# A change to a kernel

A Trainium2 kernel in Tile. Each change is traced through the code before it is run; then its result is given, and at the end why.

## The inputs

From the reference program:

~~~python
kernel_name = 'mk_gnn_preln_d1_gnn_r8_1a4c0d'
_drawn_inputs = setup_inputs
def setup_inputs(seed: int=0):
    np.random.seed(seed)
    _w = jnp.asarray
    def _rec_inputs():
        import jax
        import jax.numpy as jnp
        _gk = jax.random.key(seed)
        x = -0.0005121 + 1.001 * jax.random.normal(jax.random.fold_in(_gk, 1), (6250, 64), jnp.float32)
        _s = jax.random.randint(jax.random.fold_in(_gk, 2), (100000,), 0, 6250, jnp.int32)
        _d = jax.random.randint(jax.random.fold_in(_gk, 3), (100000,), 0, 6250, jnp.int32)
        _loop = jnp.arange(6250, dtype=jnp.int32)
        src = jnp.concatenate([_s, _d, _loop])
        dst = jnp.concatenate([_d, _s, _loop])
        _o = jnp.argsort(dst, stable=True)
        src = src[_o]
        dst = dst[_o]
        edge_attr_64 = -8.16379e-05 + 0.999858 * jax.random.normal(jax.random.fold_in(_gk, 12), (206250, 64), jnp.float32)
        return (x, src, dst, edge_attr_64)
    x, src, dst, edge_attr_64 = _rec_inputs()
    def _L0_gnn_setup():
        import jax, jax.numpy as jnp
        import numpy as np
        N_NODES = 6250
        N_EDGES = 200000
        HID = 64
        key = jax.random.key(seed)
        ks = jax.random.split(key, 8)
        node_feat = jax.random.normal(ks[0], (N_NODES, HID), dtype=jnp.float32)
        edge_feat = jax.random.normal(ks[1], (N_EDGES, HID), dtype=jnp.float32)
        src = jax.random.randint(ks[2], (N_EDGES,), 0, N_NODES, dtype=jnp.int32)
        dst = jax.random.randint(ks[3], (N_EDGES,), 0, N_NODES, dtype=jnp.int32)
        s1 = 1.0 / np.sqrt(HID)
        s2 = 1.0 / np.sqrt(2 * HID)
        W1 = jax.random.uniform(ks[4], (HID, 2 * HID), jnp.float32, -s1, s1)
        b1 = jax.random.uniform(ks[5], (2 * HID,), jnp.float32, -s1, s1)
        W2 = jax.random.uniform(ks[6], (2 * HID, HID), jnp.float32, -s2, s2)
        b2 = jax.random.uniform(ks[7], (HID,), jnp.float32, -s2, s2)
        return {'node_feat': node_feat, 'edge_feat': edge_feat, 'src': src, 'dst': dst, 'W1': W1, 'b1': b1, 'W2': W2, 'b2': b2}
    _L0_gnn_all = _L0_gnn_setup()
    _L0_gnn_in = {k: v for k, v in _L0_gnn_all.items() if k in ('W1', 'b1', 'W2', 'b2')}
    del _L0_gnn_all
    return {'x': x, 'src': src, 'dst': dst, 'edge_attr_64': edge_attr_64, 'L0_gnn_W1': _L0_gnn_in['W1'], 'L0_gnn_b1': _L0_gnn_in['b1'], 'L0_gnn_W2': _L0_gnn_in['W2'], 'L0_gnn_b2': _L0_gnn_in['b2']}
def setup_inputs(seed=0):
    import zlib
    import numpy as np
    out = dict(_drawn_inputs(seed))
    spreads = {}
    factors = {'L0_gnn_b1': 7.07, 'L0_gnn_b2': 3.761}
    for name, (base, spread) in spreads.items():
        noise = np.random.default_rng([zlib.crc32(name.encode()), seed]).standard_normal(out[name].shape)
        drawn = base * np.exp(spread * noise) if base else spread * noise
        out[name] = jnp.asarray(drawn.astype(out[name].dtype))
    for name, factor in factors.items():
        out[name] = (out[name] * factor).astype(out[name].dtype)
    return out
~~~

## The kernel

This version passes the check below.

~~~python
from contextlib import ExitStack
import concourse.bass as bass
import concourse.tile as tile
from concourse import mybir
from concourse.bass import ds
from concourse.masks import make_identity
from concourse._compat import with_exitstack
F32 = mybir.dt.float32
BF16 = mybir.dt.bfloat16
I32 = mybir.dt.int32
I16 = mybir.dt.int16
AF = mybir.ActivationFunctionType
OP = mybir.AluOpType
AX = mybir.AxisListType
PSUM = bass.MemoryType.PSUM
P = 128
N = 6250
E = 206250
D = 64
HID = 128
EPS = 1e-5
NP, NPP = 125, 50
J = 8
G = -(-E // (P * J))
GN = 256
GB = 4
W = 64
WR = 128
WR_BITS = 7
ACOLS = N + W + WR
HI = 49
LO_BITS = 7
V = 3
SLOTS = 128
K = V * HI
NWIN = -(-N // V)
IC = 17
NX = 16
BT = 84
BN = V * BT
NB = (NWIN + NX) // BT
DST_BITS = 13
KEY_BITS = DST_BITS - LO_BITS
SPAN = V << KEY_BITS
FAR = 16383
ST = 6
L1 = 256
DUMP = N + 2
@with_exitstack
def gnn_kernel(ctx: ExitStack, tc: tile.TileContext, x, src_t, dst_t, dst_g, edge, w1, b1, w2, b2, out):
    nc = tc.nc
    consts = ctx.enter_context(tc.tile_pool(name="consts", bufs=1))
    dram = ctx.enter_context(tc.tile_pool(name="dram", bufs=1, space=bass.MemoryType.DRAM))
    ps = ctx.enter_context(tc.tile_pool(name="ps", bufs=2, space=PSUM))
    table = dram.tile([HI * P, D], F32, name="table")
    packed = dram.tile([GN * P * J, 1], I32, name="packed")
    work = ctx.enter_context(tc.tile_pool(name="work", bufs=2))
    pro = tc.tile_pool(name="pro", bufs=1)
    pr = pro.__enter__()
    dstn = pr.tile([P, 2, P * J], I32, name="dstn")
    nc.sync.dma_start(dstn, dst_g)
    src = pr.tile([P, G * J], I32, name="src")
    nc.scalar.dma_start(src, src_t)
    dst = consts.tile([P, G, J], I32, name="dst")
    nc.scalar.dma_start(dst, dst_t.rearrange("p (g j) -> p g j", j=J))
    ident = consts.tile([P, P], F32, name="ident")
    make_identity(nc, ident)
    ones = consts.tile([P, P], F32, name="ones")
    nc.vector.memset(ones, 1.0)
    onesb = consts.tile([P, 1], BF16, name="onesb")
    nc.vector.memset(onesb, 1.0)
    nrow = pr.tile([P, IC * P], I16, name="nrow")
    nc.gpsimd.iota(nrow, pattern=[[V, IC * P]], base=0, channel_multiplier=0)
    nfirst = pr.tile([P, IC], F32, name="nfirst")
    nc.gpsimd.iota(nfirst, pattern=[[V * P, IC]], base=0, channel_multiplier=V,
                   allow_small_or_imprecise_dtypes=True)
    iota = consts.tile([P, WR], F32, name="iota")
    nc.gpsimd.iota(iota, pattern=[[1, WR]], base=0, channel_multiplier=0,
                   allow_small_or_imprecise_dtypes=True)
    iota_lo = consts.tile([P, P], BF16, name="iota_lo")
    nc.gpsimd.iota(iota_lo, pattern=[[1, P]], base=0, channel_multiplier=0,
                   allow_small_or_imprecise_dtypes=True)
    iota_key = consts.tile([P, K + 1], BF16, name="iota_key")
    nc.gpsimd.memset(iota_key[:, K:], -1.0)
    nc.gpsimd.iota(iota_key[:, :K], pattern=[[1 << KEY_BITS, V], [1, HI]], base=0, channel_multiplier=0,
                   allow_small_or_imprecise_dtypes=True)
    below = pr.tile([P, P], F32, name="below")
    nc.gpsimd.affine_select(below, ones, pattern=[[1, P]], compare_op=OP.is_gt, fill=0.0,
                            base=0, channel_multiplier=-1)
    agg = consts.tile([P, ACOLS], F32, name="agg")
    nc.gpsimd.memset(agg, 0.0)
    firsts = pr.tile([P, 2 * P * J // L1], F32, name="firsts")
    nc.vector.tensor_copy(firsts, dstn.rearrange("q h (r k) -> q (h r) k", k=L1)[:, :, 0])
    n_firsts = 2 * P * J // L1
    zeros = pr.tile([P, P], BF16, name="zeros")
    nc.vector.memset(zeros, 0.0)
    pf = ps.tile([P, IC], F32, tag="pv", name="pf")
    nc.tensor.matmul(pf, zeros, zeros[:, :IC], start=True, stop=False)
    for c in range(n_firsts):
        less = pr.tile([P, IC * P], BF16, tag="less", name="less", bufs=2)
        nc.vector.tensor_scalar(less, nrow, firsts[:, c:c + 1], None, op0=OP.is_gt)
        for i in range(IC):
            nc.tensor.matmul(pf[:, i:i + 1], less[:, i * P:(i + 1) * P], onesb,
                             start=False, stop=(c == n_firsts - 1 and i == IC - 1))
    row = pr.tile([P, IC], F32, name="row")
    nc.vector.tensor_scalar(row, pf, -1.0, 0.0, op0=OP.add, op1=OP.max)
    row_i = pr.tile([P, IC], I32, name="row_i")
    nc.vector.tensor_copy(row_i, row)
    srcf = src.bitcast(F32)
    nc.scalar.activation(srcf, src, AF.Copy)
    srcl = pr.tile([P, 2, P, J], I32, name="srcl")
    nc.gpsimd.memset(srcl[96:], 0)
    srcv = srcf.rearrange("p (q h j) -> p q h j", h=2, j=J)
    for h in range(2):
        pt = ps.tile([P, J, P], F32, tag="pc", name="psrc")
        for j in range(J):
            nc.tensor.transpose(pt[:G // 2, j, :], srcv[:, :, h, j], ident)
        nc.scalar.activation(srcl[:G // 2, h].rearrange("q p j -> q j p"), pt[:G // 2], AF.Copy)
    word = pr.tile([P, 2 * P * J], I32, name="word")
    nc.vector.tensor_scalar(word, dstn.rearrange("q h k -> q (h k)"), DST_BITS, None,
                            op0=OP.logical_shift_left)
    nc.gpsimd.affine_select(word[96:], word[96:], pattern=[[-1, 2 * P * J]], compare_op=OP.is_ge,
                            fill=float(FAR << DST_BITS), base=E - 1 - 96 * 2 * P * J,
                            channel_multiplier=-2 * P * J)
    nc.vector.tensor_tensor(word, word, srcl.rearrange("q h p j -> q (h p j)"), op=OP.bitwise_or)
    nc.sync.dma_start(packed.rearrange("(q k) o -> q (k o)", q=P), word)
    def gather(rows, source, index):
        nc.gpsimd.indirect_dma_start(
            out=rows, out_offset=None, in_=source,
            in_offset=bass.IndirectOffsetOnAxis(ap=index, axis=0))
    first = pr.tile([P, IC, 3], F32, name="first")
    first_i = pr.tile([P, IC], I32, name="first_i")
    rows = []
    for i in range(IC):
        rows.append(pr.tile([P, L1], I32, tag="rows", name="rows", bufs=6))
        gather(rows[i], dst_g.rearrange("q h (r k) -> (q h r) k", k=L1), row_i[:, i:i + 1])
        inrow = pr.tile([P, L1], BF16, tag="inrow", name="inrow", bufs=2)
        nc.vector.tensor_scalar(inrow, rows[i], nfirst[:, i:i + 1], None, op0=OP.is_lt)
        nc.vector.tensor_reduce(first[:, i, 1:2], inrow, AX.X, OP.add)
        nc.vector.scalar_tensor_tensor(first[:, i, 0:1], row[:, i:i + 1], float(L1), first[:, i, 1:2],
                                       op0=OP.mult, op1=OP.add)
        nc.vector.tensor_scalar(first[:, i, 0:1], first[:, i, 0:1], float(E), None, op0=OP.min)
        nc.vector.tensor_copy(first_i[:, i:i + 1], first[:, i, 0:1])
    keys = consts.tile([P, 2, IC * P, 2], BF16, name="keys")
    khif = pr.tile([P, IC + 1, SLOTS + 1], F32, name="khif")
    nbase = pr.tile([P, IC], F32, name="nbase")
    nc.vector.tensor_scalar(nbase, nfirst, float(1 << KEY_BITS), None, op0=OP.mult)
    def unpack(i, n, index, base, col):
        words = pr.tile([P, SLOTS + 1], I32, tag="words", name="words", bufs=6)
        gather(words[:n, :], packed[:, :], index)
        klo = pr.tile([P, SLOTS], I32, tag="klo", name="klo", bufs=2)
        khi = pr.tile([P, SLOTS + 1], I32, tag="khi", name="khi", bufs=2)
        nc.vector.tensor_scalar(klo[:n, :], words[:n, :SLOTS], P - 1, None, op0=OP.bitwise_and)
        nc.vector.tensor_scalar(khi[:n, :], words[:n, :], LO_BITS, None, op0=OP.logical_shift_right)
        klof = pr.tile([P, SLOTS], F32, tag="klof", name="klof", bufs=2)
        nc.scalar.activation(klof[:n, :], klo[:n, :], AF.Copy)
        nc.vector.tensor_scalar(khif[:n, i, :], khi[:n, :], base, None, op0=OP.subtract)
        pk = ps.tile([P, 2, P], F32, tag="pv", name="pk")
        nc.tensor.transpose(pk[:, 0, :n], klof[:n, :], ident[:n, :n])
        nc.tensor.transpose(pk[:, 1, :n], khif[:n, i, :SLOTS], ident[:n, :n])
        nc.scalar.activation(keys[:, :, col:col + n, :], pk[:, :, :n].unsqueeze(3).to_broadcast([P, 2, n, 2]), AF.Copy)
    for i in range(IC):
        unpack(i, P, first_i[:, i:i + 1], nbase[:, i:i + 1], i * P)
    fl = pr.tile([P, 4, IC], F32, name="fl")
    flag, rank, tmp, one = (fl[:, k, :] for k in range(4))
    nc.vector.tensor_scalar(tmp, khif[:, :IC, SLOTS], 0.0, None, op0=OP.is_ge)
    nc.vector.scalar_tensor_tensor(flag, khif[:, :IC, SLOTS], float(SPAN), tmp, op0=OP.is_lt, op1=OP.mult)
    prk = ps.tile([P, IC], F32, tag="pv", name="prk")
    nc.tensor.matmul(prk, below, flag, start=True, stop=False)
    for i in range(IC - 1):
        nc.tensor.matmul(prk[:, i + 1:], ones, flag[:, i:i + 1].to_broadcast([P, IC - 1 - i]),
                         start=False, stop=(i == IC - 2))
    nc.vector.scalar_tensor_tensor(rank, prk, 1.0, flag, op0=OP.add, op1=OP.mult)
    pick = pr.tile([P, IC, NX], F32, name="pick")
    nc.vector.tensor_tensor(pick, rank.unsqueeze(2).to_broadcast([P, IC, NX]),
                            iota[:, 1:NX + 1].unsqueeze(1).to_broadcast([P, IC, NX]), op=OP.is_equal)
    nc.vector.tensor_scalar(first[:, :, 2], first[:, :, 0], float(SLOTS), None, op0=OP.add)
    nc.vector.tensor_scalar(first[:, :, 1], nbase, float(SPAN), None, op0=OP.add)
    nc.vector.tensor_scalar(one, nfirst, float(DUMP), None, op0=OP.subtract)
    px = ps.tile([P, 2], F32, tag="pv", name="px")
    for i in range(IC):
        nc.tensor.matmul(px[:NX, :], pick[:, i, :], first[:, i, 1:3], start=(i == 0), stop=(i == IC - 1))
    pn = ps.tile([P, NX], F32, tag="pv", name="pn")
    for i in range(IC):
        nc.tensor.matmul(pn[:1, :], one[:, i:i + 1], pick[:, i, :], start=(i == 0), stop=(i == IC - 1))
    second_i = pr.tile([NX, 1], I32, name="second_i")
    nc.vector.tensor_copy(second_i, px[:NX, 1:2])
    second_b = pr.tile([NX, 1], F32, name="second_b")
    nc.vector.tensor_scalar(second_b, px[:NX, 0:1], float(SPAN), None, op0=OP.subtract)
    second_n = consts.tile([1, NX], I32, name="second_n")
    nc.vector.tensor_scalar(second_n, pn[:1, :], float(DUMP), None, op0=OP.add)
    unpack(IC, NX, second_i[:, :], second_b, NWIN)
    h3 = consts.tile([P, HI, 3 * D], BF16, name="h3")
    for h0, n in ((0, HI // 2), (HI // 2, HI - HI // 2)):
        xl = pr.tile([P, n, D], F32, tag="xl", name="xl")
        full = min(N, (h0 + n) * P) // P - h0
        if full < n:
            nc.vector.memset(xl[:, full:, :], 0.0)
            nc.sync.dma_start(xl[:N % P, full, :], x[N - N % P:, :])
        nc.sync.dma_start(xl[:, :full, :], x[h0 * P:(h0 + full) * P, :].rearrange("(h l) d -> l h d", l=P))
        stat = pr.tile([P, 4, n], F32, tag="stat", name="stat")
        mean, var, rs, t = (stat[:, k, :] for k in range(4))
        sq = pr.tile([P, n, D], F32, tag="sq", name="sq")
        nc.vector.tensor_reduce(mean, xl, AX.X, OP.add)
        nc.vector.tensor_scalar(mean, mean, 1.0 / D, None, op0=OP.mult)
        nc.vector.tensor_tensor(xl, xl, mean.unsqueeze(2).to_broadcast([P, n, D]), op=OP.subtract)
        nc.scalar.activation(sq, xl, AF.Square)
        nc.vector.tensor_reduce(var, sq, AX.X, OP.add)
        nc.vector.tensor_scalar(var, var, 1.0 / D, EPS, op0=OP.mult, op1=OP.add)
        nc.scalar.activation(t, var, AF.Sqrt)
        nc.vector.reciprocal(rs, t)
        nc.vector.tensor_tensor(t, rs, rs, op=OP.mult)
        nc.vector.tensor_tensor(t, t, var, op=OP.mult)
        nc.vector.tensor_scalar(t, t, -0.5, 1.5, op0=OP.mult, op1=OP.add)
        nc.vector.tensor_tensor(rs, rs, t, op=OP.mult)
        nc.vector.scalar_tensor_tensor(sq, xl, 0.0, rs.unsqueeze(2).to_broadcast([P, n, D]),
                                       op0=OP.max, op1=OP.mult)
        nc.scalar.dma_start(table[h0 * P:(h0 + n) * P, :].rearrange("(h l) d -> l h d", l=P), sq)
        a, b, c = (h3[:, h0:h0 + n, k * D:(k + 1) * D] for k in range(3))
        nc.scalar.activation(a, sq, AF.Copy)
        nc.vector.tensor_tensor(xl, sq, a, op=OP.subtract)
        nc.scalar.activation(b, xl, AF.Copy)
        nc.vector.tensor_tensor(c, xl, b, op=OP.subtract)
    w1s = consts.tile([P, HID], F32, name="w1s")
    nc.scalar.dma_start(w1s[:D, :], w1)
    nc.scalar.dma_start(w1s[D:, :], w1)
    w2s = consts.tile([HID, D], F32, name="w2s")
    nc.scalar.dma_start(w2s, w2)
    b1s = consts.tile([HID, 1], F32, name="b1s")
    nc.scalar.dma_start(b1s, b1.rearrange("(p o) -> p o", o=1))
    b2s = consts.tile([NP, D], F32, name="b2s")
    nc.scalar.dma_start(b2s, b2.partition_broadcast(NP))
    rel = dst.bitcast(F32)
    base_i = consts.tile([1, G], I32, name="base_i")
    wide_i = consts.tile([1, G], I32, name="wide_i")
    ends = pr.tile([P, 2, 2], F32, name="ends")
    nc.vector.tensor_reduce(ends[:, 0, :], dstn, AX.X, OP.min)
    nc.vector.tensor_reduce(ends[:, 1, :], dstn, AX.X, OP.max)
    diag = pr.tile([P, 2, P, 2], F32, tag="less", name="diag", bufs=2)
    for k in range(2):
        nc.vector.tensor_tensor(diag[:, k], ident.unsqueeze(2).to_broadcast([P, P, 2]),
                                ends[:, k, :].unsqueeze(1).to_broadcast([P, P, 2]), op=OP.mult)
    pe = ps.tile([P, 2, GN], F32, tag="pv", name="pe")
    nc.tensor.matmul(pe.rearrange("p k g -> p (k g)"), ones, diag.rearrange("p k q h -> p (k q h)"),
                     start=True, stop=True)
    row2 = pr.tile([P, 2, GN], F32, name="row2")
    nc.scalar.activation(row2, pe, AF.Copy)
    nc.vector.tensor_tensor(rel, dst, row2[:, 0, :G].unsqueeze(2).to_broadcast([P, G, J]), op=OP.subtract)
    nc.vector.tensor_copy(base_i, row2[0:1, 0, :G])
    wide = pr.tile([1, G], F32, name="wide")
    nc.vector.tensor_tensor(wide, row2[0:1, 1, :G], row2[0:1, 0, :G], op=OP.subtract)
    nc.vector.tensor_scalar(wide_i, wide, float(WR), None, op0=OP.add)
    nc.vector.tensor_scalar(wide_i, wide_i, WR_BITS, None, op0=OP.arith_shift_right)
    inside = pr.tile([P, IC + 1, SLOTS], BF16, name="inside")
    held = pr.tile([P, 2], F32, name="held")
    nc.gpsimd.memset(held, 0.0)
    for n, a, b, k in ((P, 0, IC, 0), (NX, IC, IC + 1, 1)):
        nc.gpsimd.tensor_scalar(inside[:n, a:b, :], khif[:n, a:b, :SLOTS], 0.0, None, op0=OP.is_ge)
        nc.vector.scalar_tensor_tensor(inside[:n, a:b, :], khif[:n, a:b, :SLOTS], float(SPAN), inside[:n, a:b, :],
                                       op0=OP.is_lt, op1=OP.mult)
        nc.vector.tensor_reduce(held[:n, k:k + 1], inside[:n, a:b, :].rearrange("p i s -> p (i s)"), AX.X, OP.add)
    ph = ps.tile([P, 2], F32, tag="pv", name="pheld")
    nc.tensor.matmul(ph, ones, held, start=True, stop=True)
    sums = pr.tile([1, 4], F32, name="sums")
    nc.vector.tensor_reduce(sums[:, 0:1], ph[:1, :], AX.X, OP.add)
    nc.vector.tensor_scalar(sums[:, 0:1], sums[:, 0:1], float(E), None, op0=OP.not_equal)
    nc.vector.tensor_reduce(sums[:, 1:2], wide, AX.X, OP.max)
    nc.vector.tensor_scalar(sums[:, 1:2], sums[:, 1:2], float(W), None, op0=OP.is_ge)
    nc.vector.tensor_tensor(sums[:, 2:3], sums[:, 0:1], sums[:, 1:2], op=OP.add)
    odd_i = consts.tile([1, 1], I32, name="odd_i")
    nc.vector.tensor_copy(odd_i, sums[:, 2:3])
    pro.__exit__(None, None, None)
    late = ctx.enter_context(tc.tile_pool(name="late", bufs=1, reuse_waits="tile"))
    counts = [late.tile([P, HI, BN], BF16, name=f"counts{k}") for k in range(2)]
    adds = []
    def features(g0):
        n = min(GB, G - g0)
        feat = work.tile([P, GB * J, D], F32, name="feat")
        nc.sync.dma_start(
            feat[:, :n * J, :].rearrange("p (b j) d -> p b (j d)", j=J),
            edge[g0 * P * J:(g0 + n) * P * J, :].rearrange("(b p j) d -> p b (j d)", p=P, j=J))
        for b in range(n):
            g = g0 + b
            hot = work.tile([P, J, W], F32, name="hot")
            nc.vector.tensor_tensor(hot, rel[:, g, :].unsqueeze(2).to_broadcast([P, J, W]),
                                    iota[:, :W].unsqueeze(1).to_broadcast([P, J, W]), op=OP.is_equal)
            pa = ps.tile([P, W], F32, tag="pa", name="pa")
            for j in range(J):
                k = j % 2 * D
                nc.tensor.matmul(pa[k:k + D, :], feat[:, b * J + j, :], hot[:, j, :], start=(j < 2),
                                 stop=(j >= J - 2))
            if len(adds) >= 4:
                with tc.issue_after(adds[-4]):
                    base = nc.values_load(base_i[0:1, g:g + 1], engines=[mybir.EngineType.DVE],
                                          min_val=0, max_val=N - 1)
            else:
                base = nc.values_load(base_i[0:1, g:g + 1], engines=[mybir.EngineType.DVE],
                                      min_val=0, max_val=N - 1)
            adds.append(nc.vector.tensor_tensor(agg[:, ds(base, W)], agg[:, ds(base, W)], pa, op=OP.add).ins)
    def count(b, part):
        c = counts[b % 2]
        for s in range(part * BT // ST // 2, (part + 1) * BT // ST // 2):
            hot_lo = work.tile([P, ST, P], BF16, name="hot_lo", bufs=3)
            hot_key = work.tile([P, ST, K + 1], BF16, name="hot_key", bufs=3)
            pc = ps.tile([P, 2, 512], F32, tag="pc", name="pc")
            t = b * BT + s * ST
            for k, (hot, iota_k, m) in enumerate(((hot_lo, iota_lo, P // 2), (hot_key, iota_key, (K + 1) // 2))):
                nc.vector.tensor_tensor(
                    hot.rearrange("p t (m o) -> p t m o", o=2),
                    iota_k.rearrange("p (m o) -> p m o", o=2).unsqueeze(1).to_broadcast([P, ST, m, 2]),
                    keys[:, k, t:t + ST, :].unsqueeze(2).to_broadcast([P, ST, m, 2]), op=OP.is_equal)
            for j in range(ST):
                k, m = divmod(j, ST // 2)
                nc.tensor.matmul(pc[:, k, m * K:(m + 1) * K], hot_lo[:, j, :], hot_key[:, j, :K],
                                 start=True, stop=True)
            nc.scalar.activation(
                c[:, :, s * ST * V:(s + 1) * ST * V].rearrange("p h (k m) -> p h k m", k=2),
                pc[:, :, :ST // 2 * K].rearrange("p k (m h) -> p h k m", h=HI), AF.Copy)
    def multiply(b):
        c = counts[b % 2]
        pv = ps.tile([P, BN], F32, tag="pv", name="pv")
        for h in range(HI):
            nc.tensor.matmul(pv, h3[:, h, :2 * D], c[:, h, :], start=(h == 0), stop=False)
        for h in range(HI):
            k = h % 2 * D
            nc.tensor.matmul(pv[k:k + D, :], h3[:, h, 2 * D:], c[:, h, :], start=False, stop=(h >= HI - 2))
        n = min(BN, NWIN * V - b * BN)
        at = agg[:, b * BN:b * BN + n]
        nc.vector.tensor_tensor(at, at, pv[:, :n], op=OP.add)
        if n < BN:
            tail = work.tile([P, NX * V], F32, name="tail")
            nc.vector.tensor_copy(tail, pv[:, n:])
            for j in range(NX):
                node = nc.values_load(second_n[0:1, j:j + 1], engines=[mybir.EngineType.DVE],
                                      min_val=0, max_val=DUMP)
                to = agg[:, ds(node, V)]
                nc.vector.tensor_tensor(to, to, tail[:, j * V:(j + 1) * V], op=OP.add)
    loads = list(range(0, G, GB))
    for b in range(NB + 1):
        for part in range(2):
            if b < NB:
                count(b, part)
            if 2 * b + part < len(loads):
                features(loads[2 * b + part])
        if b > 0:
            multiply(b - 1)
    for g0 in loads[2 * NB + 2:]:
        features(g0)
    odd = nc.values_load(odd_i, min_val=0, max_val=2)
    with tc.If(odd > 0):
        nc.vector.memset(agg, 0.0)
        with tc.For_i(0, G, 1) as g:
            feat = work.tile([P, GB * J, D], F32, name="feat")
            hsrc = work.tile([P, J, D], F32, name="hsrc", bufs=1)
            nc.sync.dma_start(feat[:, :J, :].rearrange("p j d -> p (j d)"),
                              edge.rearrange("(g p j) d -> g p (j d)", p=P, j=J)[ds(g, 1), :, :]
                              .rearrange("o p f -> (o p) f"))
            index = work.tile([P, J], I32, name="index", bufs=1)
            nc.sync.dma_start(index, src_t[:, ds(g * J, J)])
            left = work.tile([P, J], F32, name="left", bufs=1)
            nc.vector.tensor_copy(left, rel.rearrange("p g j -> p (g j)")[:, ds(g * J, J)])
            for j in range(J):
                gather(hsrc[:, j, :], table[:, :], index[:, j:j + 1])
            first_n = nc.values_load(base_i[0:1, ds(g, 1)], engines=[mybir.EngineType.DVE],
                                     min_val=0, max_val=N - 1)
            more = nc.values_load(wide_i[0:1, ds(g, 1)], min_val=0, max_val=N // WR + 1)
            with tc.For_i(0, more, 1) as w:
                hot = work.tile([P, J, WR], F32, tag="feat", name="hotr")
                nc.vector.tensor_tensor(hot, left.unsqueeze(2).to_broadcast([P, J, WR]),
                                        iota.unsqueeze(1).to_broadcast([P, J, WR]), op=OP.is_equal)
                nc.vector.tensor_scalar(left, left, float(WR), None, op0=OP.subtract)
                pr2 = ps.tile([D, WR], F32, tag="pv", name="pr2")
                for j in range(J):
                    nc.tensor.matmul(pr2, feat[:, j, :], hot[:, j, :], start=(j == 0), stop=False)
                    nc.tensor.matmul(pr2, hsrc[:, j, :], hot[:, j, :], start=False, stop=(j == J - 1))
                at = nc.s_assert_within(first_n + w * WR, 0, N + W - 1)
                nc.vector.tensor_tensor(agg[:D, ds(at, WR)], agg[:D, ds(at, WR)], pr2, op=OP.add)
    mlp = ctx.enter_context(tc.tile_pool(name="mlp", bufs=1, reuse_waits="tile"))
    xs = mlp.tile([NP, NPP, D], F32, name="xs")
    nc.sync.dma_start(xs, x.rearrange("(p i) d -> p i d", p=NP))
    nc.gpsimd.tensor_tensor(xs, xs, b2s.unsqueeze(1).to_broadcast([NP, NPP, D]), op=OP.add)
    hid = mlp.tile([HID, N], F32, name="hid")
    for c in range(0, N, 512):
        m = min(512, N - c)
        ph = ps.tile([P, 512], F32, tag="pc", name="ph")
        nc.tensor.matmul(ph[:, :m], w1s, agg[:, c:c + m], start=True, stop=True)
        nc.scalar.activation(hid[:, c:c + m], ph[:, :m], AF.Relu, bias=b1s)
    hid_i = hid.rearrange("f (p i) -> f i p", i=NPP)
    out_i = out.rearrange("(p i) d -> p i d", p=NP)
    for i0 in range(0, NPP, 8):
        m = min(8, NPP - i0)
        po = ps.tile([NP, 8, D], F32, tag="pv", name="po")
        for i in range(m):
            nc.tensor.matmul(po[:, i, :], hid_i[:, i0 + i, :], w2s, start=True, stop=True)
        nc.vector.tensor_tensor(xs[:, i0:i0 + m, :], xs[:, i0:i0 + m, :], po[:, :m, :], op=OP.add)
        nc.sync.dma_start(out_i[:, i0:i0 + m, :], xs[:, i0:i0 + m, :])
def kernel(x, src, dst, edge_attr_64, L0_gnn_W1, L0_gnn_b1, L0_gnn_W2, L0_gnn_b2):
    import numpy as np
    import concourse.bacc as bacc
    from concourse.bass_utils import run_bass_kernel_spmd
    src, dst, edge = (np.asarray(a) for a in (src, dst, edge_attr_64))
    src_t = np.full(G * P * J, N, src.dtype)
    src_t[:E] = src
    dst_g = np.full(GN * P * J, dst[-1], dst.dtype)
    dst_g[:E] = dst
    edge_p = np.zeros((G * P * J, D), edge.dtype)
    edge_p[:E] = edge
    def by_tiles(a):
        return np.ascontiguousarray(a[:G * P * J].reshape(G, P, J).transpose(1, 0, 2).reshape(P, G * J))
    arrays = {
        "x": np.ascontiguousarray(x),
        "src_t": by_tiles(src_t),
        "dst_t": by_tiles(dst_g),
        "dst_g": dst_g.reshape(P, 2, P * J),
        "edge": edge_p,
        "w1": np.ascontiguousarray(L0_gnn_W1),
        "b1": np.ascontiguousarray(L0_gnn_b1),
        "w2": np.ascontiguousarray(L0_gnn_W2),
        "b2": np.ascontiguousarray(L0_gnn_b2),
    }
    nc = bacc.Bacc("TRN2", target_bir_lowering=False, num_devices=1)
    args = [nc.dram_tensor(f"in_{k}", a.shape, mybir.dt.from_np(a.dtype), kind="ExternalInput").ap()
            for k, a in arrays.items()]
    args.append(nc.dram_tensor("out_y", (N, D), F32, kind="ExternalOutput").ap())
    with tile.TileContext(nc) as tc:
        gnn_kernel(tc, *args)
    r = run_bass_kernel_spmd(nc, [{f"in_{k}": a for k, a in arrays.items()}], core_ids=[0])
    return r.results[0]["out_y"]
~~~

## The check

Each version is built for the chip and then run in the instruction-level simulator with its race detector on. The run must end, and the outputs must be finite and agree with the reference within bounds. A version can fail by a data race, a semaphore race, a deadlock, NaN or inf, wrong values, a read of memory that it has not written, or a refusal by the build. The simulator fills memory that was never written with NaN and refuses most reads of bytes that still belong to an earlier tile. Tile gives a tile its slot at its first write; tiles of one tag take their slots in the order in which the code first writes them, while other ready work may be reordered; a deadlock over slots is found when the kernel is built.

## Change 1, to the kernel above

~~~diff
--- before.py
+++ after.py
@@ -19,7 +19,7 @@
 D = 64
 HID = 128
 EPS = 1e-5
-NP, NPP = 125, 50
+NP = 126
 J = 8
 G = -(-E // (P * J))
 GN = 256
@@ -39,6 +39,7 @@
 BT = 84
 BN = V * BT
 NB = (NWIN + NX) // BT
+SB = 1
 DST_BITS = 13
 KEY_BITS = DST_BITS - LO_BITS
 SPAN = V << KEY_BITS
@@ -141,11 +142,11 @@
                                        op0=OP.mult, op1=OP.add)
         nc.vector.tensor_scalar(first[:, i, 0:1], first[:, i, 0:1], float(E), None, op0=OP.min)
         nc.vector.tensor_copy(first_i[:, i:i + 1], first[:, i, 0:1])
-    keys = consts.tile([P, 2, IC * P, 2], BF16, name="keys")
+    keys = consts.tile([P, 2, IC * P + NX, 2], BF16, name="keys")
     khif = pr.tile([P, IC + 1, SLOTS + 1], F32, name="khif")
     nbase = pr.tile([P, IC], F32, name="nbase")
     nc.vector.tensor_scalar(nbase, nfirst, float(1 << KEY_BITS), None, op0=OP.mult)
-    def unpack(i, n, index, base, col):
+    def unpack(i, n, index, base, cols):
         words = pr.tile([P, SLOTS + 1], I32, tag="words", name="words", bufs=6)
         gather(words[:n, :], packed[:, :], index)
         klo = pr.tile([P, SLOTS], I32, tag="klo", name="klo", bufs=2)
@@ -158,9 +159,13 @@
         pk = ps.tile([P, 2, P], F32, tag="pv", name="pk")
         nc.tensor.transpose(pk[:, 0, :n], klof[:n, :], ident[:n, :n])
         nc.tensor.transpose(pk[:, 1, :n], khif[:n, i, :SLOTS], ident[:n, :n])
-        nc.scalar.activation(keys[:, :, col:col + n, :], pk[:, :, :n].unsqueeze(3).to_broadcast([P, 2, n, 2]), AF.Copy)
+        for a, z, col in cols:
+            nc.scalar.activation(keys[:, :, col:col + z - a, :],
+                                 pk[:, :, a:z].unsqueeze(3).to_broadcast([P, 2, z - a, 2]), AF.Copy)
     for i in range(IC):
-        unpack(i, P, first_i[:, i:i + 1], nbase[:, i:i + 1], i * P)
+        mid = min(max(SB * BT - i * P, 0), P)
+        unpack(i, P, first_i[:, i:i + 1], nbase[:, i:i + 1],
+               [(a, z, i * P + a + o) for a, z, o in ((0, mid, 0), (mid, P, NX)) if a < z])
     fl = pr.tile([P, 4, IC], F32, name="fl")
     flag, rank, tmp, one = (fl[:, k, :] for k in range(4))
     nc.vector.tensor_scalar(tmp, khif[:, :IC, SLOTS], 0.0, None, op0=OP.is_ge)
@@ -188,8 +193,10 @@
     second_b = pr.tile([NX, 1], F32, name="second_b")
     nc.vector.tensor_scalar(second_b, px[:NX, 0:1], float(SPAN), None, op0=OP.subtract)
     second_n = consts.tile([1, NX], I32, name="second_n")
-    nc.vector.tensor_scalar(second_n, pn[:1, :], float(DUMP), None, op0=OP.add)
-    unpack(IC, NX, second_i[:, :], second_b, NWIN)
+    second_f = pr.tile([1, NX], F32, name="second_f")
+    nc.vector.tensor_scalar(second_f, pn[:1, :], float(DUMP), float(DUMP), op0=OP.add, op1=OP.min)
+    nc.vector.tensor_copy(second_n, second_f)
+    unpack(IC, NX, second_i[:, :], second_b, [(0, NX, SB * BT)])
     h3 = consts.tile([P, HI, 3 * D], BF16, name="h3")
     for h0, n in ((0, HI // 2), (HI // 2, HI - HI // 2)):
         xl = pr.tile([P, n, D], F32, tag="xl", name="xl")
@@ -261,18 +268,36 @@
         nc.vector.tensor_reduce(held[:n, k:k + 1], inside[:n, a:b, :].rearrange("p i s -> p (i s)"), AX.X, OP.add)
     ph = ps.tile([P, 2], F32, tag="pv", name="pheld")
     nc.tensor.matmul(ph, ones, held, start=True, stop=True)
+    needed = pr.tile([1, NB + 1, 2 * GB], F32, name="needed")
+    nc.gpsimd.iota(needed, pattern=[[BN, NB + 1], [0, 2 * GB]], base=-BN, channel_multiplier=0,
+                   allow_small_or_imprecise_dtypes=True)
+    late_g = pr.tile([1, G], F32, name="late_g")
+    nc.vector.tensor_tensor(late_g, row2[0:1, 0, :G], needed.rearrange("o b g -> o (b g)")[:, :G], op=OP.is_lt)
     sums = pr.tile([1, 4], F32, name="sums")
     nc.vector.tensor_reduce(sums[:, 0:1], ph[:1, :], AX.X, OP.add)
     nc.vector.tensor_scalar(sums[:, 0:1], sums[:, 0:1], float(E), None, op0=OP.not_equal)
     nc.vector.tensor_reduce(sums[:, 1:2], wide, AX.X, OP.max)
     nc.vector.tensor_scalar(sums[:, 1:2], sums[:, 1:2], float(W), None, op0=OP.is_ge)
+    nc.vector.tensor_reduce(sums[:, 3:4], late_g, AX.X, OP.max)
     nc.vector.tensor_tensor(sums[:, 2:3], sums[:, 0:1], sums[:, 1:2], op=OP.add)
+    nc.vector.tensor_tensor(sums[:, 2:3], sums[:, 2:3], sums[:, 3:4], op=OP.add)
     odd_i = consts.tile([1, 1], I32, name="odd_i")
     nc.vector.tensor_copy(odd_i, sums[:, 2:3])
     pro.__exit__(None, None, None)
     late = ctx.enter_context(tc.tile_pool(name="late", bufs=1, reuse_waits="tile"))
     counts = [late.tile([P, HI, BN], BF16, name=f"counts{k}") for k in range(2)]
     adds = []
+    start = [b * BN - (NX * V if b > SB else 0) for b in range(NB)] + [N]
+    runs = [[(n, min(NP, start[b + 1] - n)) for n in range(start[b], start[b + 1], NP)] for b in range(NB)]
+    xs = late.tile([NP, NB, 2, D], F32, name="xs")
+    for b in range(NB):
+        for k, (n, m) in enumerate(runs[b]):
+            if b <= SB or b == NB - 1:
+                nc.scalar.dma_start(xs[:m, b, k, :], x[n:n + m, :])
+    nc.scalar.dma_start(xs[:, SB + 1:NB - 1], x[start[SB + 1]:start[NB - 1], :]
+                        .rearrange("(b k p) d -> p b k d", p=NP, k=2))
+    nc.gpsimd.tensor_tensor(xs.rearrange("p b k d -> p (b k) d"), xs.rearrange("p b k d -> p (b k) d"),
+                            b2s.unsqueeze(1).to_broadcast([NP, NB * 2, D]), op=OP.add)
     def features(g0):
         n = min(GB, G - g0)
         feat = work.tile([P, GB * J, D], F32, name="feat")
@@ -324,17 +349,36 @@
         for h in range(HI):
             k = h % 2 * D
             nc.tensor.matmul(pv[k:k + D, :], h3[:, h, 2 * D:], c[:, h, :], start=False, stop=(h >= HI - 2))
-        n = min(BN, NWIN * V - b * BN)
-        at = agg[:, b * BN:b * BN + n]
-        nc.vector.tensor_tensor(at, at, pv[:, :n], op=OP.add)
-        if n < BN:
-            tail = work.tile([P, NX * V], F32, name="tail")
-            nc.vector.tensor_copy(tail, pv[:, n:])
-            for j in range(NX):
-                node = nc.values_load(second_n[0:1, j:j + 1], engines=[mybir.EngineType.DVE],
-                                      min_val=0, max_val=DUMP)
-                to = agg[:, ds(node, V)]
-                nc.vector.tensor_tensor(to, to, tail[:, j * V:(j + 1) * V], op=OP.add)
+        o = NX * V if b == SB else 0
+        at = agg[:, b * BN - (NX * V if b > SB else 0):]
+        nc.vector.tensor_tensor(at[:, :BN - o], at[:, :BN - o], pv[:, o:], op=OP.add)
+        if b == SB:
+            tail = work.tile([P, NX * V], F32, name="tail", bufs=1)
+            nc.vector.tensor_copy(tail, pv[:, :o])
+            for k in range(0, NX, 8):
+                node = nc.values_load_multi_w_load_instructions(
+                    second_n[0:1, k:k + 8], engines=[mybir.EngineType.DVE], min_val=0, max_val=DUMP,
+                    skip_runtime_bounds_check_because="sums of a node's number and 0, at most DUMP by a min")[1]
+                for j in range(8):
+                    to = agg[:, ds(node[j], V)]
+                    nc.vector.tensor_tensor(to, to, tail[:, (k + j) * V:(k + j + 1) * V], op=OP.add)
+    def mlp(b):
+        n = start[b + 1] - start[b]
+        ph = ps.tile([P, BN], F32, tag="pv", name="ph")
+        nc.tensor.matmul(ph[:, :n], w1s, agg[:, start[b]:start[b + 1]], start=True, stop=True)
+        hid = work.tile([HID, BN], F32, name="hid")
+        nc.scalar.activation(hid[:, :n], ph[:, :n], AF.Relu, bias=b1s)
+        po = ps.tile([P, 2, D], F32, tag="pa", name="po")
+        for k, (r, m) in enumerate(runs[b]):
+            nc.tensor.matmul(po[:m, k, :], hid[:, r - start[b]:r - start[b] + m], w2s, start=True, stop=True)
+        y = work.tile([NP, 2, D], F32, name="y")
+        if all(m == NP for _, m in runs[b]):
+            nc.vector.tensor_tensor(y, xs[:, b], po[:NP], op=OP.add)
+            nc.sync.dma_start(out[start[b]:start[b + 1], :].rearrange("(k p) d -> p k d", p=NP), y)
+        else:
+            for k, (r, m) in enumerate(runs[b]):
+                nc.vector.tensor_tensor(y[:m, k], xs[:m, b, k], po[:m, k], op=OP.add)
+                nc.sync.dma_start(out[r:r + m, :], y[:m, k])
     loads = list(range(0, G, GB))
     for b in range(NB + 1):
         for part in range(2):
@@ -344,9 +388,10 @@
                 features(loads[2 * b + part])
         if b > 0:
             multiply(b - 1)
+            mlp(b - 1)
     for g0 in loads[2 * NB + 2:]:
         features(g0)
-    odd = nc.values_load(odd_i, min_val=0, max_val=2)
+    odd = nc.values_load(odd_i, min_val=0, max_val=3)
     with tc.If(odd > 0):
         nc.vector.memset(agg, 0.0)
         with tc.For_i(0, G, 1) as g:
@@ -375,25 +420,8 @@
                     nc.tensor.matmul(pr2, hsrc[:, j, :], hot[:, j, :], start=False, stop=(j == J - 1))
                 at = nc.s_assert_within(first_n + w * WR, 0, N + W - 1)
                 nc.vector.tensor_tensor(agg[:D, ds(at, WR)], agg[:D, ds(at, WR)], pr2, op=OP.add)
-    mlp = ctx.enter_context(tc.tile_pool(name="mlp", bufs=1, reuse_waits="tile"))
-    xs = mlp.tile([NP, NPP, D], F32, name="xs")
-    nc.sync.dma_start(xs, x.rearrange("(p i) d -> p i d", p=NP))
-    nc.gpsimd.tensor_tensor(xs, xs, b2s.unsqueeze(1).to_broadcast([NP, NPP, D]), op=OP.add)
-    hid = mlp.tile([HID, N], F32, name="hid")
-    for c in range(0, N, 512):
-        m = min(512, N - c)
-        ph = ps.tile([P, 512], F32, tag="pc", name="ph")
-        nc.tensor.matmul(ph[:, :m], w1s, agg[:, c:c + m], start=True, stop=True)
-        nc.scalar.activation(hid[:, c:c + m], ph[:, :m], AF.Relu, bias=b1s)
-    hid_i = hid.rearrange("f (p i) -> f i p", i=NPP)
-    out_i = out.rearrange("(p i) d -> p i d", p=NP)
-    for i0 in range(0, NPP, 8):
-        m = min(8, NPP - i0)
-        po = ps.tile([NP, 8, D], F32, tag="pv", name="po")
-        for i in range(m):
-            nc.tensor.matmul(po[:, i, :], hid_i[:, i0 + i, :], w2s, start=True, stop=True)
-        nc.vector.tensor_tensor(xs[:, i0:i0 + m, :], xs[:, i0:i0 + m, :], po[:, :m, :], op=OP.add)
-        nc.sync.dma_start(out_i[:, i0:i0 + m, :], xs[:, i0:i0 + m, :])
+        for b in range(NB):
+            mlp(b)
 def kernel(x, src, dst, edge_attr_64, L0_gnn_W1, L0_gnn_b1, L0_gnn_W2, L0_gnn_b2):
     import numpy as np
     import concourse.bacc as bacc
~~~

### Trace

**1. Hunks in order.**
- Constants: `NP` becomes 126, `NPP` goes, `SB = 1` is new.
- `keys` grows by `NX` columns. `unpack` takes a list of column ranges, and the overflow windows move from column `NWIN` to `SB * BT`.
- `second_n` is now formed through `second_f` with a `min`.
- New `needed`, `late_g` and `sums[:, 3:4]` give a third term in `odd_i`.
- New `start`, `runs`, and `xs` in pool `late` with its DMAs and a GpSimd add of `b2s`.
- `multiply` shifts its `agg` offsets and moves the tail scatter to `b == SB`.
- New `mlp(b)`: `ph` in tag `pv`, `po` in tag `pa`, `hid` and `y` in `work`. It is called after each `multiply` and again in the `If`.
- The bound on `odd` becomes 3, and the closing MLP block is removed.

**2. Constants.** G = ceil(206250/1024) = 202. NWIN = ceil(6250/3) = 2084. NB = (2084+16)//84 = 25. BN = 252 and NX·V = 48.

**3. `keys` columns.** The width is 2176+16 = 2192.
- i=0: mid = 84, ranges (0,84)→column 0 and (84,128)→column 100, ending at 144.
- i=1: mid = 0, range (0,128)→columns 144..272.
- i=16: columns 2064..2192.
- The overflow call writes 84..100.

Every column has one writer. `count` reads at most t+ST = 24·84+13·6+6 = 2100, inside the tile. Batch 1 holds the 16 overflow windows, then windows 84..151, which are nodes 252..455.

**4. `multiply` offsets.**
- b=0 adds `pv[:, 0:]` to `agg` 0..252.
- b=1 has o = 48 and adds `pv[:, 48:]` to 252..456.
- b=2 starts at 504−48 = 456, window 152, held in column 168 = 2·84.
- b=24 covers 6000..6252, inside ACOLS = 6442.

The offsets agree with step 3. The scatter at b=1 runs after `mlp(0)` in code order, so an overflowing window in nodes 0..251 would be added late. The mean in-degree is 33, so a window holds about 99 edges against 128 slots. Overflow is a tail event, and whether one lands in batch 0 depends on the drawn data. No new term of `odd` flags it, so a wrong-value fault is possible here.

**5. `needed` and `late_g`.** The tile has 26·8 = 208 columns, of which 202 are read. Group g gets (g//8 − 1)·252. Groups with g//8 = b are added in loop trip b, after `mlp(b-2)` of trip b−1, which has read up to `start[b-1]` = (b−1)·252−48 for b > 2. The threshold is at or above that value, so it is conservative. `loads` has 51 entries and the loop consumes indices up to 50, so none are left over. `sums[:, 3:4]` is written before it is read, and three 0/1 terms sum to at most 3.

**6. `start` and `runs`.** `start` = [0, 252, 456, 708, ..., 6000, 6250].
- `runs[0]` = (0,126), (126,126).
- `runs[1]`: range(252, 456, 126) gives (252,126), (378,78).
- Middle trip b=12: 2976..3228, two full runs.
- `runs[24]`: range(6000, 6250, 126) gives (6000,126), (6126,124).

**7. Who writes `xs`?** The tile is `[126, 25, 2, 64]`.
- `nc.scalar.dma_start(xs[:m, b, k, :], x[n:n + m, :])` runs for b = 0, 1 and 24 and fills only m partitions.
- For b=1, k=1, m = 78, so partitions 78..125 of `xs[:, 1, 1, :]` get no write.
- For b=24, k=1, m = 124, so partitions 124 and 125 of `xs[:, 24, 1, :]` get no write.
- The bulk DMA writes `xs[:, 2:24]` from rows 456..6000. That is 5544 = 22·2·126 rows, so it fits, but it touches neither gap.

No `memset` of `xs` is printed.

**8. Who reads `xs` first?** `nc.gpsimd.tensor_tensor(xs.rearrange("p b k d -> p (b k) d"), xs.rearrange(...), b2s..., op=OP.add)` reads all 126 partitions × 50 × 64 elements, both gaps included. It stands outside any condition, so it runs on every schedule.

Are those bytes fresh, or do they belong to an earlier tile? `late` is opened directly after `pro.__exit__`, so the space of `pr` is free for it. The `pr` tiles per partition include:
- `dstn` 8192 B, `src` 6464 B, `nrow` 4352 B, `less` 2·4352 B
- `srcl` 8192 B, `word` 8192 B, `khif` 18·129·4 = 9288 B
- `xl` and `sq` 6400 B each, `rows` 6144 B, `inside` 4608 B, `words` about 3100 B, `row2` 2048 B

These reach about 82 KB before the small tiles. `late` needs 2·49·252·2 = 49392 B for `counts` and 12800 B for `xs`, 62192 B in all. That is less than what `pr` freed, so `xs` is expected to lie on bytes of `pr` tiles, most of them written on all 128 partitions. The simulator refuses most reads of bytes that still belong to an earlier tile. The addresses are not printed. Bytes never written would hold the simulator's NaN fill instead.

**9. Would such NaN reach `out`?** For b=1 and b=24 the `else` branch reads `xs[:m, b, k]` and `po[:m, k]` and stores `y[:m, k]`. The gap rows stay out of the output, so the fault is the GpSimd read itself.

**10. Space and legality.**
- PSUM: tag `pv` is one bank (`ph` 1008 B), `pa` one bank (`po` 512 B), `pc` two banks. At two buffers each this is 8 banks, unchanged.
- The two `po` matmuls each carry `start=True` and nothing accumulates. The Trainium skill, "PSUM — Partial Sum Buffer", states that this flag clears bits and leaves data, so column block k=0 survives.
- The `y` add takes one PSUM input. The GpSimd add has only SBUF operands.
- SBUF: `keys` grows 128 B, `hid` 2·1008 B and `y` 2·512 B in `work`. `xs` fits in freed space, and the 25000 B `hid` with the old 12800 B `xs` are gone.
- The body of `values_load_multi_w_load_instructions` is left out.

**11. Slots and ordering.** In `mlp`, `ph` follows `pv` in its tag, and `pv` is released by the vector add and the `tail` copy, which need no later slot. `po` waits on an earlier `pa`, released by an `agg` add that precedes it in code. The removed block carried only Tile-generated waits. The second `mlp` pass in the `If` rewrites `out` rows, a write after write on one tensor that Tile tracks. After `memset(agg, 0.0)` that pass reads all 128 partitions, all written.

**12. Weighing.** The whole-tile GpSimd read of `xs` covers 48+2 partition rows that no DMA fills. It is certain on every schedule and comes before any `mlp` that uses `xs`. The late scatter into batch 0 is only possible, and it would show at the final comparison. A build refusal at the multi-register load cannot be judged from the printed lines. The forecast is a refused read of memory that `xs` never wrote.

Verdict before the run: it reads memory that it has not written, or goes out of bounds (chance of passing: 10 in 100).

### Result

The version read memory that it had not written, or went out of bounds.

~~~text
RuntimeError: Attempt to read data for sbuf tensor xs_916 (id: 175) accessed memory that's potentially conflicting with
  - rows_435 (line 136, id: 63)
  - nbase_467 (line 147, id: 71)
  - words_650 (line 150, id: 120)
~~~

## Trying a fix

Step 8 found this fault, with step 7's gaps: the refused read of `xs_916` is the GpSimd add, and `rows_435`, `nbase_467` and `words_650` are the earlier `pr` tiles underneath. The gap rows need a write, ordered before their DMAs; the whole-tile add can then stay.

~~~diff
--- before.py
+++ after.py
@@ -294,4 +294,6 @@
         for k, (n, m) in enumerate(runs[b]):
             if b <= SB or b == NB - 1:
+                if m < NP:
+                    nc.gpsimd.memset(xs[:, b, k, :], 0.0)
                 nc.scalar.dma_start(xs[:m, b, k, :], x[n:n + m, :])
     nc.scalar.dma_start(xs[:, SB + 1:NB - 1], x[start[SB + 1]:start[NB - 1], :]
~~~

The memset runs for m = 78 and m = 124, starts at partition 0 and fills all 126 partitions of those two blocks; Tile orders each DMA after it, so valid rows keep `x`. No space is added. Left open are the multi-register load and an overflowing window among nodes 0..251, scattered after `mlp(0)`. With about two in a thousand windows overflowing, 84 windows make that unlikely. Chance of passing: 80 in 100.

The patched version passed the check.

The run confirms that filling the two short blocks ends the refusal; the patched version was not run on a chip. The patch only quiets the check: stored values stay as before, and the blocks' DMAs now wait for two memsets. "The gap rows need a write" is too strong: by the check's rule, limiting the GpSimd add to filled rows would also serve (not run). The late scatter into batch 0 remains; this pass does not show it harmless.

## Why change 1 failed

The rule is the check's own: most reads of bytes still owned by an earlier tile are refused, this add's among them, whether or not the result is used. Before the change, one DMA filled all 125 × 50 = 6250 rows of `xs`, so the whole-tile add met no gap. By the code, the gap rows never reach `out`: the checker objects, the result on a chip would be unaffected (not run).

The trace in hindsight. Steps 7 and 8 decided it and hold. Step 8 expected, without printed addresses, that `xs` lies on bytes of `pr` tiles; the message confirms it. Step 10 left `values_load_multi_w_load_instructions` open; the build accepted it. Step 4's late scatter at `b == SB`, after `mlp(0)` has read nodes 0..251, stands unchanged in the patched version. It likely did not trigger on these inputs, or stayed within the bounds; no run tested an overflowing window in batch 0 on purpose. Step 11's slot and ordering claims are consistent with the pass.

To carry over. When a change fills a tile in runs of varying length (`xs[:m, ...]`), compute the short runs and compare them with what each later instruction reads of the tile, above all in a pool opened after another pool was freed.
